# A change to a kernel

A Trainium2 kernel in raw Bass. Each change is traced through the code before it is run; then its result is given, and at the end why.

## The inputs

From the reference program:

~~~python
kernel_name = 'mk_adj_resnorm_d2_adj_128_e488b9'
_drawn_inputs = setup_inputs
def setup_inputs(seed: int = 0):
    np.random.seed(seed)
    _w = jnp.asarray
    def _rec_inputs():
        import jax
        import jax.numpy as jnp
        _gk = jax.random.key(seed)
        x = -0.000929 + 1 * jax.random.normal(jax.random.fold_in(_gk, 1), (8192, 128), jnp.float32)
        _a = jax.random.bernoulli(jax.random.fold_in(_gk, 2), 0.00390625, (8192, 8192))
        _a = jnp.logical_or(_a, jnp.swapaxes(_a, -1, -2))
        _a = jnp.logical_or(_a, jnp.eye(8192, dtype=bool))
        adj = _a.astype(jnp.int32)
        return x, adj
    x, adj = _rec_inputs()
    def _L0_gnn_setup():
        import jax
        import jax.numpy as jnp
        import numpy as np
        from jax import lax
        N = 8192
        F = 128
        CHUNK = 64
        key = jax.random.key(seed)
        kx, ka = jax.random.split(key)
        X = jax.random.normal(kx, (N, F), dtype=jnp.float32)
        adj = jax.random.randint(ka, (N, N), 0, 2, dtype=jnp.int32)
        return {'X': X, 'adj': adj}
    _L0_gnn_all = _L0_gnn_setup()
    _L0_gnn_in = {k: v for k, v in _L0_gnn_all.items() if k in ()}
    del _L0_gnn_all
    def _L1_gnn_setup():
        import jax, jax.numpy as jnp
        import numpy as np
        N = 8192
        IN = 128
        OUT = 128
        THR = 0.0001
        ALPHA = 0.2
        NEG = -1000000000.0
        key = jax.random.key(seed)
        k1, k2, k3, k4 = jax.random.split(key, 4)
        inp = jax.random.normal(k1, (N, IN), jnp.float32)
        W = jax.random.normal(k2, (IN, OUT), jnp.float32) * (1.414 * np.sqrt(2.0 / (IN + OUT)))
        a = jax.random.normal(k3, (2 * OUT, 1), jnp.float32) * (1.414 * np.sqrt(2.0 / (2 * OUT + 1)))
        adj = jax.random.randint(k4, (N, N), 0, 2, jnp.int32)
        return {'input': inp, 'W': W, 'a': a, 'adj': adj, 'M': N}
    _L1_gnn_all = _L1_gnn_setup()
    _L1_gnn_in = {k: v for k, v in _L1_gnn_all.items() if k in ('W', 'a', )}
    del _L1_gnn_all
    return {
        "x": x,
        "adj": adj,
        "L1_gnn_W": _L1_gnn_in["W"],
        "L1_gnn_a": _L1_gnn_in["a"],
    }
def setup_inputs(seed=0):
    import zlib
    import numpy as np
    out = dict(_drawn_inputs(seed))
    spreads = {}
    factors = {}
    for name, (base, spread) in spreads.items():
        noise = np.random.default_rng([zlib.crc32(name.encode()), seed]).standard_normal(out[name].shape)
        drawn = base * np.exp(spread * noise) if base else spread * noise
        out[name] = jnp.asarray(drawn.astype(out[name].dtype))
    for name, factor in factors.items():
        out[name] = (out[name] * factor).astype(out[name].dtype)
    return out
~~~

## The kernel

This version passes the check below. Parts that the changes do not touch are left out, as marked.

~~~python
from contextlib import ExitStack
import concourse.bass as bass
from concourse import mybir
P = 128
ALU = mybir.AluOpType
ACT = mybir.ActivationFunctionType
AX_X = mybir.AxisListType.X
BF16 = mybir.dt.bfloat16
F32 = mybir.dt.float32
I32 = mybir.dt.int32
BJ = P - 1
BLOCKS = 5
GROUPS = 13
NBLK = GROUPS * BLOCKS
GCOLS = BLOCKS * BJ
CHUNK = 512
TILES = CHUNK // P
PICKS = 5
FIELD = 4
MOST = 2 ** FIELD - 1
FAR = 3.0e38
BIG = 2.0 ** 96
BAD = -1.0e31
THR = 0.0001
ALPHA = 0.2
EPS = 1e-5
FLOOR = -1.0e38
NO_LOGIT = -1.0e20
TINY = 1.0e-30
FAINT = 2.0 ** -60
def resnorm_graph_kernel(nc, x, adj, W, a, out):
    N, F = x.shape
    OUT = W.shape[1]
    assert F == P and OUT == P
    CHUNKS = N // CHUNK
    START = [min(g * GCOLS, N - GCOLS) for g in range(GROUPS)]
    assert (GROUPS - 1) * GCOLS < N <= GROUPS * GCOLS
    NT = N // P
    TOTAL = CHUNKS * GROUPS
    CU = NBLK
    PIECES = 4
    PW = N // PIECES
    WIDE = 1024
    MAX_SLOTS = TOTAL * BLOCKS * BJ
    two_apart = [g % 3 for g in range(GROUPS - 1)] + [1]
    three_apart = [g % 3 for g in range(GROUPS - 1)] + [3]
    RANKS = PICKS - 1
    d_dram = nc.dram_tensor("d_scratch", (1, N), F32, kind="Internal").ap()
    pen_dram = nc.dram_tensor("pen_scratch", (N, N), BF16, kind="Internal").ap()
    ctx = ExitStack()
    with ctx:
        def sb(name, shape, dt):
            return ctx.enter_context(nc.sbuf_tensor(name, shape, dt))
        def sem(name):
            return ctx.enter_context(nc.semaphore(name))
        x_all = sb("x_all", [P, NBLK, F], F32)
        nodes = x_all[:, 0:N // F, :].rearrange("p b f -> p (b f)")
        s_all = sb("s_all", [P, NT], F32)
        ident = sb("ident", [P, P], BF16)
        identf = sb("identf", [P, P], F32)
        W_sb = sb("W_sb", [P, OUT], F32)
        a_sb = sb("a_sb", [P, 2], F32)
        half = sb("half", [P, 1], F32)
        big = sb("big", [P, 1], F32)
        ones_f = sb("ones_f", [P, 1], F32)
        low = sb("low", [P, 1], F32)
        l0 = ExitStack()
        def sb0(name, shape, dt):
            return l0.enter_context(nc.sbuf_tensor(name, shape, dt))
        parts = sb0("parts", [P, 3, NBLK, F], BF16)
        adj_i = sb0("adj_i", [P, TILES, GCOLS], I32)
        adj_b = sb0("adj_b", [P, 3, TILES, BLOCKS, P], BF16)
        adj_t = sb0("adj_t", [P, 2, CHUNK], BF16)
        code = sb0("code", [P, 4, BLOCKS, CHUNK], BF16)
# ... lines 75 to 92 left out
        low_c = sb0("low_c", [P, 4], F32)
        gone = sb0("gone", [1, 4, F], F32)
        gone_b = sb0("gone_b", [1, 3, F], BF16)
        with nc.sbuf_tensor("sel_all", [P, 4 + RANKS, BLOCKS, CHUNK], BF16) as sel_all:
            first, sel = sel_all[:, 0:4, :, :], sel_all[:, 4:4 + RANKS, :, :]
        m_acc = sb0("m_acc", [P, 2, CHUNK], F32)
        m_x = sb0("m_x", [P, 2, TILES, F], F32)
        m_y = sb0("m_y", [P, 2, TILES, F], F32)
        m_sq = sb0("m_sq", [P, F], F32)
        m_x1T = sb0("m_x1T", [P, 2, CHUNK], F32)
        m_hT = sb0("m_hT", [P, 2, CHUNK], F32)
        m_st = sb0("m_st", [P, CHUNKS, 5, TILES], F32)
        m_bad = sb0("m_bad", [1, CHUNK], F32)
        m_d = sb0("m_d", [1, 2, CHUNK], F32)
        l0.close()
        l1 = ExitStack()
        def sb1(name, shape, dt):
            return l1.enter_context(nc.sbuf_tensor(name, shape, dt))
        hid = sb1("hid", [P, NT, OUT], F32)
        dcol = sb1("dcol", [P, N], F32)
        dlow = sb1("dlow", [P, N - PW], F32)
        wts = sb1("wts", [P, 2, N], F32)
        pen = sb1("pen", [P, 3, PW], BF16)
        wT = sb1("wT", [P, 2, WIDE], F32)
        dmax4 = sb1("dmax4", [P, 2, PIECES], F32)
        cnt4 = sb1("cnt4", [P, 2, PIECES], F32)
# ... lines 119 to 121 left out
        t_e = W_sb[:, :]
        t_p = sb1("t_p", [P, F], F32)
        t_q = x_all[:, NBLK - 1, :]
        mean = sb1("mean", [P, 2], F32)
        var_all = sb1("var_all", [P, NT], F32)
        std_all = s_all
        rstd_all = var_all
        l1.close()
        ps = ctx.enter_context(nc.psum_tensor("ps", [P, 8, 512], F32))
        ps_g, ps_x, ps_c = ps[:, 0:BLOCKS, :], ps[:, 5, :], ps[:, 6, :]
        ps_t = ps[:, 7, :].bitcast(BF16)
        ps_max, ps_x1T = [ps[:, 0, :], ps[:, 1, :]], [ps[:, 2, :], ps[:, 3, :]]
        ps_h, ps_hT, ps_d, ps_hsum = ps[:, 4, :], ps[:, 5, :], ps[0:1, 6, :], ps[0:1, 7, :]
        const_step = sem("const_step")
        const_ready = sem("const_ready")
        row_clear = sem("row_clear")
        w_loaded = sem("w_loaded")
        x_loaded = [sem(f"x_loaded{g}") for g in range(GROUPS)]
        hi_ready = sem("hi_ready")
        lo_ready = sem("lo_ready")
        last_ready = sem("last_ready")
        rest_ready = sem("rest_ready")
        mid_ready = sem("mid_ready")
        low_step = sem("low_step")
        low_turned = sem("low_turned")
# ... lines 147 to 176 left out
        m_xin = [sem("m_xin0"), sem("m_xin1")]
        m_taken = sem("m_taken")
        m_turned = sem("m_turned")
        m_step = sem("m_step")
        m_added = sem("m_added")
        m_centred = sem("m_centred")
        m_squared = sem("m_squared")
        m_var = sem("m_var")
        m_std = sem("m_std")
        m_x1done = sem("m_x1done")
        m_fixed = sem("m_fixed")
        m_sdone = sem("m_sdone")
        m_x1turned = sem("m_x1turned")
        m_x1Tout = sem("m_x1Tout")
        m_hdone = sem("m_hdone")
        m_hout = sem("m_hout")
        m_ddone = sem("m_ddone")
        m_dout = [sem("m_dout0"), sem("m_dout1")]
        d_in = sem("d_in")
        pen_in = [sem("pen_in0"), sem("pen_in1"), sem("pen_in2")]
        low_ready = sem("low_ready")
        bent_ready = sem("bent_ready")
        leaky_ready = sem("leaky_ready")
        logit_ready = sem("logit_ready")
        counted = sem("counted")
        dmax_ready = sem("dmax_ready")
        shift_ready = sem("shift_ready")
        exp_done = sem("exp_done")
        thr_step = sem("thr_step")
        thr_done = sem("thr_done")
# ... lines 207 to 216 left out
        THR_STEPS = 8
        FIN = 7
        QT = NT // 4
        RUNS = N // WIDE
        HALF = RUNS // PIECES
# ... lines 222 to 225 left out
        COUNT_CREDIT = 4
        block = ctx.enter_context(nc.Block())
        def carry(eng):
            eng.sem_inc(waits_carried, 1)
        def read_picks(eng, slot):
            carry(eng)
            return eng.value_load(picks[:, slot:slot + 1, 0], min_val=0, max_val=2 ** (FIELD * BLOCKS) - 1)
        def more_of(eng, word, q):
            return eng.snap((word >> (FIELD * q)) & MOST, min_val=0, max_val=MOST)
        def rounds_of(eng, more):
            return eng.snap(more + ((more + 1) >> FIELD) * (BJ - PICKS - MOST), min_val=0, max_val=BJ - PICKS)
        @block.sync
        def _(sp):
            for s, credit in ((groups_done, 1), (picks_ready, 1), (pair_kept[0], 1), (pair_kept[1], 1),
                              (solo_kept, 1), (maxima_kept, 1), (x_maxed, 1)):
                sp.sem_inc(s, credit)
            for s, credit in ((turned, 2 * RUNS), (turned_out, 2), (mixed, 2), (counted, COUNT_CREDIT), (fin_step, 1)):
                sp.sem_inc(s, credit)
            def load_adj(c, g, t):
                sp.dma_start(adj_i[:, t, :],
                             adj[bass.ds(c * CHUNK + t * P, P), START[g]:START[g] + GCOLS]
                             ).then_inc(adj_loaded[t], 16)
            for t in range(TILES):
                load_adj(0, 0, t)
            sp.dma_start(W_sb[:, :], W).then_inc(w_loaded, 16)
            sp.dma_start(a_sb[:, :], a.rearrange("(k p) o -> p (k o)", p=P),
                         allow_slow_non_contiguous=True).then_inc(w_loaded, 16)
            def move_counts(m, slot):
                sp.wait_ge(code_ready, (m + 1) * BLOCKS)
                sp.wait_ge(picks_ready, m + 1)
                carry(sp)
                sp.dma_start(counts[:, :], code[0:1, slot, :, :]).then_inc(counts_moved, 16)
            def move_fields(m):
                sp.wait_ge(fields_made, m + 1)
                carry(sp)
                sp.dma_start(field_row[:, :], field[:, :]).then_inc(fields_moved, 16)
            def keep_pen(c, g, t):
                sp.dma_start(pen_dram[bass.ds(c * CHUNK + t * P, P), START[g]:START[g] + GCOLS], pen_o[:, t, :]
                             ).then_inc(pen_kept[t], 16)
# ... lines 265 to 274 left out
                    m = c * GROUPS + g
                    move_counts(m + 1, three_apart[(g + 1) % GROUPS])
                    for t in range(TILES):
                        sp.wait_ge(pen_made, TILES * (m + 3) + t + 1)
                        carry(sp)
                        load_adj(c if g + 4 < GROUPS else nxt, (g + 4) % GROUPS, t)
                        keep_pen(c if g + 3 < GROUPS else nxt, (g + 3) % GROUPS, t)
                        if t == 1:
                            move_fields(m + 1)
            sp.wait_ge(layer0_done, 1)
            for t in range(TILES):
                sp.wait_ge(adj_loaded[t], 16 * (TOTAL + 4))
            for c in range(CHUNKS + 2):
                if c < CHUNKS:
                    if c > 1:
                        sp.wait_ge(m_added, c - 1)
                    sp.dma_start(m_x[:, c % 2, :, :], x[c * CHUNK:(c + 1) * CHUNK, :]
                                 .rearrange("(t p) f -> p t f", p=P)).then_inc(m_xin[c % 2], 16)
                if c > 1:
                    sp.wait_ge(m_fixed, c - 1)
                    sp.dma_start(d_dram[0:1, (c - 2) * CHUNK:(c - 1) * CHUNK], m_d[:, c % 2, :]
                                 ).then_inc(m_dout[c % 2], 16)
            for par in range(2):
                sp.wait_ge(m_dout[par], 8 * CHUNKS)
            sp.wait_ge(m_x1done, CHUNKS)
            sp.wait_ge(m_sdone, CHUNKS)
            sp.wait_ge(m_hout, 2 * CHUNKS)
            sp.dma_start(dcol[:, :], d_dram.broadcast_to([P, N])).then_inc(d_in, 16)
            for t in range(TILES):
                sp.wait_ge(pen_kept[t], 16 * (TOTAL + 3))
            def load_pen(t, k):
                sp.wait_ge(counted, PIECES * t + counts_in[k])
                carry(sp)
                sp.dma_start(pen[:, pen_of[k], :], pen_dram[bass.ds(t * P, P), k * PW:(k + 1) * PW]
                             ).then_inc(pen_in[pen_of[k]], 16)
            with sp.Fori(0, NT) as t:
                for k in range(PIECES):
                    load_pen(t, k)
            for k in range(4):
                sp.wait_ge(scaled, k + 1)
                sp.dma_start(out[k * QT * P:(k + 1) * QT * P, :].rearrange("(t p) f -> p t f", p=P),
                             nodes[:, k * QT * P:(k + 1) * QT * P].rearrange("p (t f) -> p t f", f=F)
                             ).then_inc(stored, 16)
            sp.wait_ge(stored, 16 * 4)
        @block.gpsimd
        def _(pool):
            steps = [0]
            def step(ins):
                steps[0] += 1
                ins.then_inc(const_step, 1)
                pool.wait_ge(const_step, steps[0])
            step(pool.memset(adj_b[:, :, :, :, 0:1], 1.0))
            step(pool.memset(ones_f[:, :], 1.0))
            for tile in (ident, identf):
                step(pool.memset(tile[:, :], 0.0))
                step(pool.affine_select(out=tile[:, :], in_=tile[:, :], compare_op=ALU.not_equal,
                                        fill=1.0, base=0, pattern=[[-1, P]], channel_multiplier=1))
            step(pool.memset(rank_w[:, :], -1.0))
            step(pool.affine_select(out=rank_w[:, :], in_=rank_w[:, :], compare_op=ALU.is_gt,
                                    fill=0.0, base=0, pattern=[[1, P]], channel_multiplier=-1))
            step(pool.affine_select(out=rank_w[:, :], in_=rank_w[:, :], compare_op=ALU.not_equal,
                                    fill=128.0, base=0, pattern=[[-1, P]], channel_multiplier=1))
            step(pool.memset(rank_w[:, 0:1], -1.0))
            step(pool.memset(rank_w[0:1, :], 0.0))
            step(pool.memset(rank_w[0:1, 0:1], 128.0))
            step(pool.iota(code_k[:, :], pattern=[[-1, P + PICKS]], base=128, channel_multiplier=0,
# ... lines 341 to 352 left out
            step(pool.memset(big[:, :], BIG))
            pool.memset(half[:, :], BIG / 2).then_inc(const_ready, 1)
        @block.scalar
        def _(act):
# ... lines 357 to 362 left out
            def convert(m, g, t):
                act.wait_ge(adj_loaded[t], 16 * (m + 1))
                act.activation(adj_b[:, two_apart[g], t, :, 1:P],
                               adj_i[:, t, :].rearrange("p (b j) -> p b j", j=BJ),
                               ACT.Sign).then_inc(converted, 1)
                if not isinstance(m, int) or m > 0:
                    act.wait_ge(pen_kept[t], 16 * m)
                act.activation(pen_o[:, t, :], adj_i[:, t, :], ACT.Relu, bias=big[:, 0:1], scale=-BIG
                               ).then_inc(pen_made, 1)
            def take_transposed(u, j):
                act.wait_ge(t_done, u + 1)
                if not isinstance(u, int) or u > 1:
                    act.wait_ge(rank_done, u if j == 0 else u - 1)
                act.activation(adj_t[:, j % 2, :], ps_t[:, (j % 2) * CHUNK:(j % 2 + 1) * CHUNK], ACT.Square
                               ).then_inc(t_out, 1)
            def take_code(u, g, q):
                act.wait_ge(rank_done, u + 1)
                act.activation(code[:, three_apart[g], q, :], ps_c[:, :], ACT.Copy).then_inc(code_ready, 1)
                act.activation(first[:, three_apart[g], q, :], ps_c[:, :], ACT.Relu, bias=edge[:, 0:1]
                               ).then_inc(first_ready, 1)
            def sum_excess(m):
                act.wait_ge(counts_moved, 16 * (m + 1))
                act.activation(excess[:, :], counts[:, :], ACT.Relu, bias=edge[0:BLOCKS, 1:2], scale=-1.0,
                               accum_out=excess_sum[:, :]).then_inc(excess_summed, 1)
            def make_fields(m):
                act.wait_ge(excess_summed, m + 1)
                carry(act)
                act.activation(field[:, :], excess_sum[:, :], ACT.Relu, bias=field_w[:, 1:2], scale=field_w[:, 0:1]
                               ).then_inc(fields_made, 1)
            def pack_fields(m, slot):
                act.wait_ge(fields_moved, 16 * (m + 1))
                act.activation(excess[0:1, 0:BLOCKS], field_row[:, :], ACT.Copy, accum_out=word_f[:, :]
                               ).then_inc(word_summed, 1)
                act.wait_ge(word_summed, m + 1)
                act.activation(picks[:, slot, :], word_f[:, :], ACT.Relu, bias=edge[0:1, 2:3], scale=-1.0
                               ).then_inc(picks_ready, 1)
            act.wait_ge(row_clear, 1)
            def high_part(g):
                blocks = slice(g * BLOCKS, (g + 1) * BLOCKS)
                act.wait_ge(x_loaded[g], 32)
                act.activation(parts[:, 0, blocks, :], x_all[:, blocks, :], ACT.Copy).then_inc(hi_ready, 1)
            def middle_part(g):
                blocks = slice(g * BLOCKS, (g + 1) * BLOCKS)
                act.wait_ge(rest_ready, g + 1)
                act.activation(parts[:, 1, blocks, :], x_all[:, blocks, :], ACT.Copy).then_inc(mid_ready, 1)
            split = 0
            for g in range(2):
# ... lines 410 to 451 left out
            def deviations(c):
                act.wait_ge(m_var, c + 1)
                act.activation(m_st[:, c, 4, :], m_st[:, c, 3, :], ACT.Sqrt).then_inc(m_std, 1)
            def take_hidden(c):
                act.wait_ge(m_hdone, c + 1)
                act.activation(m_hT[:, c % 2, :], ps_hT, ACT.Copy).then_inc(m_hout, 1)
                act.activation(hid[:, c * TILES:(c + 1) * TILES, :], ps_h.rearrange("p (t f) -> p t f", f=OUT),
                               ACT.Copy).then_inc(m_hout, 1)
            def squares(c):
                act.wait_ge(m_centred, c + 1)
                for t in range(TILES):
                    if c > 0 or t > 0:
                        act.wait_ge(m_squared, c * TILES + t)
                    act.activation(m_sq[:, :], m_y[:, c % 2, t, :], ACT.Square, accum_out=m_st[:, c, 2, t:t + 1]
                                   ).then_inc(m_squared, 1)
            def take_x1(c):
                act.wait_ge(m_x1turned, c + 1)
                act.activation(m_x1T[:, c % 2, :], ps_x1T[c % 2], ACT.Copy).then_inc(m_x1Tout, 1)
            for i in range(CHUNKS + 4):
                if 0 <= i - 2 < CHUNKS:
                    deviations(i - 2)
                if 0 <= i - 3 < CHUNKS:
                    take_hidden(i - 3)
                if 0 <= i - 1 < CHUNKS:
                    squares(i - 1)
                if 0 <= i - 2 < CHUNKS:
                    take_x1(i - 2)
            act.wait_ge(d_in, 16)
            def bend(t, par):
                act.wait_ge(turned, RUNS * t + RUNS)
                act.activation(wts[:, par, N - PW:N], dcol[:, N - PW:N], ACT.Relu,
                               bias=s_all[:, bass.ds(t, 1)], scale=1.0 - ALPHA).then_inc(bent_ready, 1)
            def count(t, par, k):
                act.wait_ge(logit_ready, PIECES * t + k + 1)
                act.activation(pen[:, pen_of[k], :], wts[:, par, k * PW:(k + 1) * PW], ACT.Sign, bias=half[:, 0:1],
                               accum_out=cnt4[:, par, k:k + 1]).then_inc(counted, 1)
            def exps(t, par, k):
                w = wts[:, par, k * PW:(k + 1) * PW]
                act.wait_ge(shift_ready, t + 1)
                act.wait_ge(counted, PIECES * t + k + 1 + COUNT_CREDIT)
                act.activation(w, w, ACT.Exp, bias=col[:, par, 2:3],
                               accum_out=sum4[:, par, k:k + 1]).then_inc(exp_done, 1)
            def take_turned(t, j):
                J = RUNS * t + j
                act.wait_ge(turned, J + 1 + 2 * RUNS)
                act.wait_ge(mixed, J + 1)
                act.activation(wT[:, j % 2, :], ps[:, 2 * ring[j]:2 * ring[j] + 2, :].rearrange("p a b -> p (a b)"),
                               ACT.Copy).then_inc(turned_out, 1)
            def elu(t):
                act.wait_ge(fin_step, FIN * t + 3)
                act.activation(t_p[:, :], t_e, ACT.Exp).then_inc(elu_exp, 1)
# ... lines 503 to 551 left out
        def _(pe):
            pe.wait_ge(const_ready, 1)
            def transposes(u, m, g, q):
                j = g * BLOCKS + q
                if q == 0:
                    pe.wait_ge(converted, TILES * (m + 1))
                if not isinstance(u, int) or u > 1:
                    pe.wait_ge(t_out, u if j == 0 else u - 1)
                h = (j % 2) * CHUNK
                for t in range(TILES):
                    last = pe.transpose(ps_t[:, h + t * P:h + (t + 1) * P], adj_b[:, two_apart[g], t, q, :], ident[:, :])
                last.then_inc(t_done, 1)
            def ranks(u, g, q):
                j = g * BLOCKS + q
                pe.wait_ge(t_out, u + 1)
                if not isinstance(u, int) or u > 0:
                    pe.wait_ge(code_ready, u)
                    pe.wait_ge(first_ready, u)
                pe.matmul(ps_c[:, :], rank_w[:, :], adj_t[:, j % 2, :], start=True, stop=True
                          ).then_inc(rank_done, 1)
            slots = pe.alloc_register("pe_slots")
            def gather(dst, blk, picked):
                for part in range(3):
                    last = pe.matmul(dst, parts[:, part, blk, :], picked, start=(part == 0), stop=(part == 2))
                return last
# ... lines 577 to 580 left out
            def gather_first(g, k):
                nth = pe.snap(firsts, min_val=1, max_val=MAX_SLOTS)
                kept = pe.snap(slots, min_val=1, max_val=MAX_SLOTS)
                pe.wait_ge(x_first, nth)
                pe.wait_ge(x_maxed, kept)
                carry(pe)
                gather(ps_x[:, :], g * BLOCKS + k, sel_x[:, k, :]).then_inc(x_gathered, 1)
                pe.reg_add(firsts, firsts, 1)
                pe.reg_add(slots, slots, 1)
            def gather_more(more, g, k):
                with pe.If(more > 1):
                    rounds = rounds_of(pe, more)
                    with pe.Fori(1, rounds):
                        nth = pe.snap(laters, min_val=1, max_val=MAX_SLOTS)
                        kept = pe.snap(slots, min_val=1, max_val=MAX_SLOTS)
                        pe.wait_ge(x_sel, nth)
                        pe.wait_ge(x_maxed, kept)
                        carry(pe)
                        gather(ps_x[:, :], g * BLOCKS + k, sel_y[:, :]).then_inc(x_gathered, 1)
                        pe.reg_add(laters, laters, 1)
                        pe.reg_add(slots, slots, 1)
# ... lines 602 to 605 left out
            pe.wait_ge(low_step, 2)
            pe.transpose(ps_x[:, 0:P], low_p[:, :], identf[:, :]).then_inc(low_turned, 1)
            pe.wait_ge(low_step, 7)
            pe.transpose(ps_x[0:1, 0:P], low_c[:, 3:4], identf[:, :]).then_inc(low_turned, 1)
            pe.wait_ge(gone_ready, 3)
            with pe.Fori(0, CHUNKS) as c:
                for g in range(GROUPS):
# ... lines 613 to 616 left out
                    for k in range(PICKS):
# ... lines 618 to 626 left out
                        for p in range(2):
                            pe.wait_ge(pair_kept[p], b + 1)
                            for q in (2 * p, 2 * p + 1):
                                last = gather(ps_g[:, q, :], g * BLOCKS + q, picked[:, q, :])
                            last.then_inc(pair_done[p], 1)
                        if j > 0:
                            gather_more(*late)
# ... lines 634 to 640 left out
                        if j == CU - 1:
                            gather_more(*late)
            pe.wait_ge(w_loaded, 32)
            def turn_max(c):
                pe.wait_ge(m_taken, c + 1)
                for t in range(TILES):
                    last = pe.transpose(ps_max[c % 2][:, t * P:(t + 1) * P], m_acc[:, c % 2, t * P:(t + 1) * P],
                                        identf[:, :])
                last.then_inc(m_turned, 1)
            def turn_x1(c):
                pe.wait_ge(m_x1done, c + 1)
                if c > 1:
                    pe.wait_ge(m_sdone, c - 1)
                    pe.wait_ge(m_x1Tout, c - 1)
                for t in range(TILES):
                    n = c * CHUNK + t * P
                    last = pe.transpose(ps_x1T[c % 2][:, t * P:(t + 1) * P], nodes[:, n:n + P], identf[:, :])
                last.then_inc(m_x1turned, 1)
            def hidden(c):
                pe.wait_ge(m_x1Tout, c + 1)
                if c > 0:
                    pe.wait_ge(m_hout, 2 * c)
                pe.matmul(ps_hT, W_sb[:, :], m_x1T[:, c % 2, :], start=True, stop=True)
                for t in range(TILES):
                    last = pe.matmul(ps_h[:, t * P:(t + 1) * P], m_x1T[:, c % 2, t * P:(t + 1) * P], W_sb[:, :],
                                     start=True, stop=True)
                last.then_inc(m_hdone, 1)
            def scores(c):
                pe.wait_ge(m_hout, 2 * c + 1)
                if c > 0:
                    pe.wait_ge(m_fixed, c)
                pe.matmul(ps_d, a_sb[:, 1:2], m_hT[:, c % 2, :], start=True, stop=True)
                pe.matmul(ps_hsum, ones_f[:, :], m_hT[:, c % 2, :], start=True, stop=True)
                for t in range(TILES):
                    last = pe.matmul(ps_x1T[c % 2][:, t:t + 1], m_hT[:, c % 2, t * P:(t + 1) * P], a_sb[:, 0:1],
                                     start=True, stop=True)
                last.then_inc(m_ddone, 1)
            for i in range(CHUNKS + 4):
                if i < CHUNKS:
                    turn_max(i)
                if 0 <= i - 3 < CHUNKS:
                    hidden(i - 3)
                if 0 <= i - 2 < CHUNKS:
                    turn_x1(i - 2)
                if 0 <= i - 3 < CHUNKS:
                    scores(i - 3)
            po = [ps[:, 6, 0:OUT], ps[:, 7, 0:OUT]]
            def turn(t, par, j):
                pe.wait_ge(thr_done, PIECES * t + j // HALF + 1)
                pe.wait_ge(turned_out, RUNS * t + j - back[j] + 3)
                for i in range(WIDE // P):
                    b = WIDE // P * j + i
                    last = pe.transpose(ps[:, 2 * ring[j] + i // 4, (i % 4) * P:(i % 4 + 1) * P],
                                        wts[:, par, b * P:(b + 1) * P], identf[:, :])
                last.then_inc(turned, 1)
            def mix(t, par, j):
                pe.wait_ge(turned_out, RUNS * t + j + 3)
                for i in range(WIDE // P):
                    b = WIDE // P * j + i
                    last = pe.matmul(po[par], wT[:, j % 2, i * P:(i + 1) * P], hid[:, b, :],
                                     start=(b == 0), stop=(b == NT - 1))
                last.then_inc(mixed, 1)
            with pe.Fori(0, NT // 2) as i:
                for par in range(2):
# ... lines 705 to 711 left out
        def _(dve):
# ... lines 713 to 715 left out
            def last_part(g):
                blocks = slice(g * BLOCKS, (g + 1) * BLOCKS)
                dve.wait_ge(rest_ready, g + 1)
                dve.wait_ge(mid_ready, g + 1)
                dve.tensor_tensor(parts[:, 2, blocks, :], x_all[:, blocks, :], parts[:, 1, blocks, :], ALU.subtract
                                  ).then_inc(last_ready, 1)
# ... lines 722 to 739 left out
            dve.wait_ge(low_step, 3)
            dve.tensor_scalar(low_c[:, 0:1], low[:, :], -1.0, None, ALU.mult).then_inc(low_step, 1)
            dve.wait_ge(low_step, 4)
            dve.tensor_tensor(low_c[:, 1:2], low_c[:, 0:1], low[:, :], ALU.max).then_inc(low_step, 1)
            dve.wait_ge(low_step, 5)
            dve.tensor_scalar(low_c[:, 2:3], low_c[:, 1:2], 2.0 ** -8, FAINT, ALU.mult, ALU.add).then_inc(low_step, 1)
            dve.wait_ge(low_step, 6)
            dve.tensor_tensor(low_c[:, 3:4], low[:, :], low_c[:, 2:3], ALU.subtract).then_inc(low_step, 1)
# ... lines 748 to 766 left out
            def select(m, g, k):
                if k == 1:
                    dve.wait_ge(code_ready, (m + 1) * BLOCKS)
                dve.tensor_scalar(sel[:, k - 1, :, :], code[:, three_apart[g], :, :], cap_k[:, k:k + 1],
                                  128.0 - k, ALU.min, ALU.is_equal).then_inc(sel_ready, 1)
            def keep_pair(b, j, c, p):
                dve.wait_ge(pair_done[p], b + 1)
                acc, got = best[:, 2 * p:2 * p + 2, :], ps_g[:, 2 * p:2 * p + 2, :]
                if j == 0:
                    dve.wait_ge(maxima_kept, c + 1)
                    dve.tensor_copy(acc, got).then_inc(pair_kept[p], 1)
                else:
                    dve.wait_ge(pair_kept[p], b + 1)
                    dve.tensor_tensor(acc, acc, got, ALU.max).then_inc(pair_kept[p], 1)
            def keep_solo(b, j, c):
                dve.wait_ge(solo_done, b + 1)
                if j == 0:
                    dve.tensor_copy(best[:, 4, :], ps_g[:, 4, :]).then_inc(solo_kept, 1)
                else:
                    dve.wait_ge(solo_kept, b + 1)
                    dve.tensor_tensor(best[:, 4, :], best[:, 4, :], ps_g[:, 4, :], ALU.max).then_inc(solo_kept, 1)
            def select_first(slot, q):
                dve.tensor_scalar(sel_x[:, q, :], code[:, slot, q, :], cap_k[:, PICKS:PICKS + 1], 128.0 - PICKS,
                                  ALU.min, ALU.is_equal).then_inc(x_first, 1)
            def keep_extra(nth, b):
                dve.wait_ge(x_gathered, nth)
                dve.wait_ge(pair_kept[0], b + 2)
                dve.tensor_tensor(best[:, 0, :], best[:, 0, :], ps_x[:, :], ALU.max).then_inc(x_maxed, 1)
                dve.wait_ge(x_maxed, nth + 1)
                carry(dve)
            def keep_extras(more, slot, q, b):
                with dve.If(more > 0):
                    rounds = rounds_of(dve, more)
                    base = dve.snap(slots, min_val=1, max_val=MAX_SLOTS)
                    with dve.If(rounds > 1):
                        with dve.Fori(1, rounds) as e:
                            dve.wait_ge(x_gathered, base + e - 1)
                            carry(dve)
                            dve.tensor_scalar(sel_y[:, :], code[:, slot, q, :],
                                              cap_k[:, bass.ds(e + PICKS, 1)], code_k[:, bass.ds(e + PICKS, 1)],
                                              ALU.min, ALU.is_equal).then_inc(x_sel, 1)
                            keep_extra(base + e - 1, b)
                    keep_extra(base + rounds - 1, b)
# ... lines 810 to 847 left out
                dve.wait_ge(maxima_step, 2 * c + 2)
                dve.wait_ge(solo_kept, (c + 1) * CU + 1)
                dve.tensor_tensor(nodes[:, bass.ds(c * CHUNK, CHUNK)], best[:, 0, :], best[:, 4, :], ALU.max
                                  ).then_inc(maxima_kept, 1)
            dve.wait_ge(maxima_kept, CHUNKS + 1)
            dve.wait_ge(sel_ready, TOTAL * RANKS + 1)
            dve.wait_ge(first_ready, (TOTAL + 2) * BLOCKS)
            dve.sem_inc(layer0_done, 1)
            def per_row(c, stat):
                return m_st[:, c, stat, :].unsqueeze(2).broadcast_to([P, TILES, F])
            def finish_scores(c, n):
                dve.wait_ge(m_ddone, c + 1)
                dve.tensor_scalar(m_bad[:, :], ps_hsum, 0.0, BAD, ALU.is_equal, ALU.mult).then_inc(m_step, 1)
                dve.wait_ge(m_step, n + 1)
                if c > 1:
                    dve.wait_ge(m_dout[c % 2], 16 * (c // 2))
                dve.tensor_tensor(m_d[:, c % 2, :], m_bad[:, :], ps_d, ALU.add).then_inc(m_fixed, 1)
                dve.wait_ge(m_fixed, c + 1)
                dve.tensor_scalar(s_all[:, c * TILES:(c + 1) * TILES], ps_x1T[c % 2][:, 0:TILES], 1.0 - ALPHA, None,
                                  ALU.mult).then_inc(m_sdone, 1)
            def take_max(c):
                mx = nodes[:, c * CHUNK:(c + 1) * CHUNK]
                if c > 1:
                    dve.wait_ge(m_turned, c - 1)
                dve.scalar_tensor_tensor(m_acc[:, c % 2, :], mx, low[:, :], mx, ALU.is_ge, ALU.mult
                                         ).then_inc(m_taken, 1)
            def variance(c):
                dve.wait_ge(m_squared, TILES * (c + 1))
                dve.tensor_scalar(m_st[:, c, 3, :], m_st[:, c, 2, :], 1.0 / F, EPS, ALU.mult, ALU.add
                                  ).then_inc(m_var, 1)
            def centre(c, n):
                y = m_y[:, c % 2, :, :]
                dve.wait_ge(m_turned, c + 1)
                dve.wait_ge(m_xin[c % 2], 16 * (c // 2 + 1))
                if c > 1:
                    dve.wait_ge(m_x1done, c - 1)
                dve.tensor_tensor(y, ps_max[c % 2].rearrange("p (t f) -> p t f", f=F), m_x[:, c % 2, :, :],
                                  ALU.add).then_inc(m_added, 1)
                dve.wait_ge(m_added, c + 1)
                dve.tensor_reduce(m_st[:, c, 0, :], y, AX_X, ALU.add).then_inc(m_step, 1)
                dve.wait_ge(m_step, n + 1)
                dve.tensor_scalar(m_st[:, c, 1, :], m_st[:, c, 0, :], 1.0 / F, None, ALU.mult).then_inc(m_step, 1)
                dve.wait_ge(m_step, n + 2)
                dve.tensor_tensor(y, y, per_row(c, 1), ALU.subtract).then_inc(m_centred, 1)
            def scale_rows(c, n):
                dve.wait_ge(m_std, c + 1)
                dve.wait_ge(m_centred, c + 1)
                dve.reciprocal(m_st[:, c, 0, :], m_st[:, c, 4, :]).then_inc(m_step, 1)
                dve.wait_ge(m_step, n + 1)
                dve.tensor_tensor(nodes[:, c * CHUNK:(c + 1) * CHUNK].rearrange("p (t f) -> p t f", f=F),
                                  m_y[:, c % 2, :, :], per_row(c, 0), ALU.mult).then_inc(m_x1done, 1)
            steps = 0
            for i in range(CHUNKS + 4):
                if 0 <= i - 4 < CHUNKS:
                    finish_scores(i - 4, steps)
                    steps += 1
                if i < CHUNKS:
                    take_max(i)
                if 0 <= i - 2 < CHUNKS:
                    variance(i - 2)
                if 0 <= i - 1 < CHUNKS:
                    centre(i - 1, steps)
                    steps += 2
                if 0 <= i - 2 < CHUNKS:
                    scale_rows(i - 2, steps)
                    steps += 1
            dve.wait_ge(d_in, 16)
            dve.tensor_scalar(dlow[:, :], dcol[:, 0:N - PW], ALPHA, None, ALU.mult).then_inc(low_ready, 1)
            dve.wait_ge(low_ready, 1)
            def open_columns(t, par, k):
                n = PIECES * t + k
                piece = slice(k * PW, (k + 1) * PW)
                w = wts[:, par, piece]
                if k < PIECES - 1:
                    dve.wait_ge(turned, RUNS * t + HALF * (k + 1))
                    carry(dve)
                    dve.scalar_tensor_tensor(w, dcol[:, piece], s_all[:, bass.ds(t, 1)], dlow[:, piece],
                                             ALU.add, ALU.max).then_inc(leaky_ready, 1)
                else:
                    dve.wait_ge(bent_ready, t + 1)
                    carry(dve)
                    dve.scalar_tensor_tensor(w, dcol[:, piece], ALPHA, w, ALU.mult, ALU.add
                                             ).then_inc(leaky_ready, 1)
            def close_columns(t, par, k):
                n = PIECES * t + k
                w = wts[:, par, k * PW:(k + 1) * PW]
                dve.wait_ge(leaky_ready, n + 1)
                dve.wait_ge(pen_in[pen_of[k]], (32 * t + 16 * (k // 2) if pen_of[k] == 1 else 16 * t) + 16)
                carry(dve)
                dve.tensor_tensor_reduce(w, w, pen[:, pen_of[k], :], 1.0, FLOOR,
                                         ALU.subtract, ALU.max, dmax4[:, par, k:k + 1]).then_inc(logit_ready, 1)
            def row_max(t, par):
                dve.wait_ge(logit_ready, PIECES * (t + 1))
                dve.tensor_reduce(col[:, par, 0:1], dmax4[:, par, :], AX_X, ALU.max).then_inc(dmax_ready, 1)
            def shift(t, par):
                dve.wait_ge(dmax_ready, t + 1)
                dve.tensor_scalar(col[:, par, 2:3], col[:, par, 0:1], NO_LOGIT, -1.0, ALU.max, ALU.mult
                                  ).then_inc(shift_ready, 1)
            def row_step(t, n, par):
                def cl(i):
                    return col[:, par, i:i + 1]
                if n == 1:
                    dve.wait_ge(exp_done, PIECES * (t + 1))
                    dve.tensor_reduce(cl(3), sum4[:, par, :], AX_X, ALU.add).then_inc(thr_step, 1)
                elif n == 2:
                    dve.wait_ge(thr_step, THR_STEPS * t + 1)
                    dve.tensor_scalar(cl(4), cl(3), TINY, THR, ALU.max, ALU.mult).then_inc(thr_step, 1)
                elif n == 3:
                    dve.wait_ge(thr_step, THR_STEPS * t + 2)
                    dve.tensor_scalar(cl(3), cl(3), TINY, None, ALU.max).then_inc(thr_step, 1)
                elif n == 4:
                    dve.wait_ge(counted, PIECES * (t + 1) + COUNT_CREDIT)
                    dve.tensor_reduce(cl(7), cnt4[:, par, :], AX_X, ALU.add).then_inc(thr_step, 1)
                elif n == 5:
                    dve.wait_ge(thr_step, THR_STEPS * t + 3)
                    dve.reciprocal(cl(5), cl(3)).then_inc(thr_step, 1)
                elif n == 6:
                    dve.wait_ge(thr_step, THR_STEPS * t + 4)
                    dve.tensor_scalar(cl(9), cl(7), 0.5, 0.5 * N, ALU.mult, ALU.add).then_inc(thr_step, 1)
                elif n == 7:
                    dve.wait_ge(thr_step, THR_STEPS * t + 5)
                    dve.scalar_tensor_tensor(cl(6), cl(5), THR, cl(5), ALU.is_gt, ALU.mult).then_inc(thr_step, 1)
                else:
                    dve.wait_ge(thr_step, THR_STEPS * t + 7)
                    dve.tensor_tensor(cl(8), cl(6), cl(9), ALU.mult).then_inc(thr_step, 1)
            def threshold(t, par, k):
                w = wts[:, par, k * PW:(k + 1) * PW]
                if k == 0:
                    dve.wait_ge(thr_step, THR_STEPS * t + 2)
                dve.scalar_tensor_tensor(w, w, col[:, par, 4:5], w, ALU.is_ge, ALU.mult).then_inc(thr_done, 1)
            def finish(t, n, par):
                x1 = nodes[:, bass.ds(t * P, P)]
                if n == 1:
# ... lines 981 to 984 left out
                    dve.scalar_tensor_tensor(t_y[:, :], ps[:, 6 + par, 0:OUT], col[:, par, 8:9], hid[:, t, :],
                                             ALU.mult, ALU.add).then_inc(fin_step, 1)
                elif n == 2:
                    dve.wait_ge(fin_step, FIN * t + 2)
                    dve.tensor_scalar(t_e, t_y[:, :], 0.0, None, ALU.min).then_inc(fin_step, 1)
                elif n == 3:
                    dve.wait_ge(elu_exp, t + 1)
# ... lines 992 to 998 left out
                elif n == 5:
                    dve.wait_ge(fin_step, FIN * t + 5)
                    dve.tensor_scalar(mean[:, 1:2], mean[:, 0:1], 1.0 / F, None, ALU.mult).then_inc(fin_step, 1)
                elif n == 6:
                    dve.wait_ge(fin_step, FIN * t + 6)
                    carry(dve)
                    dve.tensor_scalar(x1, t_q, mean[:, 1:2], None, ALU.subtract).then_inc(fin_step, 1)
                else:
                    dve.wait_ge(fin_step, FIN * t + 7)
# ... lines 1008 to 1073 left out
            for n in range(1, FIN + 1):
                finish(NT - 1, n, 1)
            dve.wait_ge(fin_step, FIN * NT + 1)
            dve.tensor_scalar(std_all[:, :], var_all[:, :], 1.0 / F, EPS, ALU.mult, ALU.add
                              ).then_inc(end_step, 1)
# ... lines 1079 to 1081 left out
            for k in range(4):
                q = nodes[:, k * QT * P:(k + 1) * QT * P].rearrange("p (t f) -> p t f", f=F)
                dve.tensor_tensor(q, q, rstd_all[:, k * QT:(k + 1) * QT].unsqueeze(2)
                                  .broadcast_to([P, QT, F]), ALU.mult).then_inc(scaled, 1)
_INS = ["x", "adj", "L1_gnn_W", "L1_gnn_a"]
def kernel(**inputs):
# ... lines 1088 to 1092 left out
    for name in _INS:
        a = _np.ascontiguousarray(inputs[name])
        arrays[f"in_{name}"] = a
        args.append(nc.dram_tensor(f"in_{name}", a.shape, mybir.dt.from_np(a.dtype), kind="ExternalInput").ap())
    shape = inputs["x"].shape
    args.append(nc.dram_tensor("out_x", shape, F32, kind="ExternalOutput").ap())
# ... lines 1099 to 1102 left out
~~~

## The check

Each version is built for the chip and then run in the instruction-level simulator with its race detector on. The run must end, and the outputs must be finite and agree with the reference within bounds. A version can fail by a data race, a semaphore race, a deadlock, NaN or inf, wrong values, a read of memory that it has not written, or a refusal by the build. The simulator fills memory that was never written with NaN and refuses most reads of bytes that still belong to an earlier tile. The race detector takes semaphore waits and drains, with what follows from them, as order. Queue order serves between TensorE's matmuls and transposes, except in the row-tile case below; on another engine it does not order a compute instruction's write after an earlier compute instruction's read, whatever the distance. It also counts as data races, when nothing orders them, two engines on one PSUM bank and 32-partition quadrant, reads included; two matmuls from different row tiles of one tiling mode into one bank and quadrant; and two Pool instructions in which different Q7 cores both read or both write the same 16 partitions, the cores being counted from each operand's start partition. A wait on an engine's compute instruction covers its earlier compute instructions. Most reads of SBUF or PSUM bytes last written under another tensor's name are refused, padding included.

## Change 1, to the kernel above

~~~diff
--- before.py
+++ after.py
@@ -59,7 +59,7 @@
         ident = sb("ident", [P, P], BF16)
         identf = sb("identf", [P, P], F32)
         W_sb = sb("W_sb", [P, OUT], F32)
-        a_sb = sb("a_sb", [P, 2], F32)
+        a_sb = sb("a_sb", [P, 3], F32)
         half = sb("half", [P, 1], F32)
         big = sb("big", [P, 1], F32)
         ones_f = sb("ones_f", [P, 1], F32)
@@ -102,8 +102,9 @@
         m_x1T = sb0("m_x1T", [P, 2, CHUNK], F32)
         m_hT = sb0("m_hT", [P, 2, CHUNK], F32)
         m_st = sb0("m_st", [P, CHUNKS, 5, TILES], F32)
-        m_bad = sb0("m_bad", [1, CHUNK], F32)
-        m_d = sb0("m_d", [1, 2, CHUNK], F32)
+        m_bad = sb0("m_bad", [P, TILES], F32)
+        m_dcols = sb0("m_dcols", [P, NT], F32)
+        m_d = sb0("m_d", [TILES, 2, P], F32)
         l0.close()
         l1 = ExitStack()
         def sb1(name, shape, dt):
@@ -131,7 +132,7 @@
         ps_g, ps_x, ps_c = ps[:, 0:BLOCKS, :], ps[:, 5, :], ps[:, 6, :]
         ps_t = ps[:, 7, :].bitcast(BF16)
         ps_max, ps_x1T = [ps[:, 0, :], ps[:, 1, :]], [ps[:, 2, :], ps[:, 3, :]]
-        ps_h, ps_hT, ps_d, ps_hsum = ps[:, 4, :], ps[:, 5, :], ps[0:1, 6, :], ps[0:1, 7, :]
+        ps_h, ps_hT, ps_d = ps[:, 4, :], ps[:, 5, :], [ps[0:TILES, 6, 0:P], ps[0:TILES, 7, 0:P]]
         const_step = sem("const_step")
         const_ready = sem("const_ready")
         row_clear = sem("row_clear")
@@ -191,6 +192,8 @@
         m_hdone = sem("m_hdone")
         m_hout = sem("m_hout")
         m_ddone = sem("m_ddone")
+        m_dturned = sem("m_dturned")
+        m_dcopied = sem("m_dcopied")
         m_dout = [sem("m_dout0"), sem("m_dout1")]
         d_in = sem("d_in")
         pen_in = [sem("pen_in0"), sem("pen_in1"), sem("pen_in2")]
@@ -248,7 +251,7 @@
             for t in range(TILES):
                 load_adj(0, 0, t)
             sp.dma_start(W_sb[:, :], W).then_inc(w_loaded, 16)
-            sp.dma_start(a_sb[:, :], a.rearrange("(k p) o -> p (k o)", p=P),
+            sp.dma_start(a_sb[:, 0:2], a.rearrange("(k p) o -> p (k o)", p=P),
                          allow_slow_non_contiguous=True).then_inc(w_loaded, 16)
             def move_counts(m, slot):
                 sp.wait_ge(code_ready, (m + 1) * BLOCKS)
@@ -284,22 +287,27 @@
             sp.wait_ge(layer0_done, 1)
             for t in range(TILES):
                 sp.wait_ge(adj_loaded[t], 16 * (TOTAL + 4))
-            for c in range(CHUNKS + 2):
-                if c < CHUNKS:
-                    if c > 1:
-                        sp.wait_ge(m_added, c - 1)
-                    sp.dma_start(m_x[:, c % 2, :, :], x[c * CHUNK:(c + 1) * CHUNK, :]
-                                 .rearrange("(t p) f -> p t f", p=P)).then_inc(m_xin[c % 2], 16)
-                if c > 1:
-                    sp.wait_ge(m_fixed, c - 1)
-                    sp.dma_start(d_dram[0:1, (c - 2) * CHUNK:(c - 1) * CHUNK], m_d[:, c % 2, :]
-                                 ).then_inc(m_dout[c % 2], 16)
-            for par in range(2):
-                sp.wait_ge(m_dout[par], 8 * CHUNKS)
+            def spread(c):
+                sp.wait_ge(m_dout[c % 2], 16 * (c // 2 + 1))
+                part = slice(c * CHUNK, (c + 1) * CHUNK)
+                sp.dma_start(dcol[:, part], d_dram[0:1, part].broadcast_to([P, CHUNK])).then_inc(d_in, 16)
+            for i in range(CHUNKS + 3):
+                if i < CHUNKS:
+                    if i > 1:
+                        sp.wait_ge(m_added, i - 1)
+                    sp.dma_start(m_x[:, i % 2, :, :], x[i * CHUNK:(i + 1) * CHUNK, :]
+                                 .rearrange("(t p) f -> p t f", p=P)).then_inc(m_xin[i % 2], 16)
+                c = i - 2
+                if 0 <= c < CHUNKS:
+                    sp.wait_ge(m_dcopied, c + 1)
+                    sp.dma_start(d_dram[0:1, c * CHUNK:(c + 1) * CHUNK].rearrange("o (t p) -> (o t) p", p=P),
+                                 m_d[:, c % 2, :]).then_inc(m_dout[c % 2], 16)
+                if 0 <= i - 3 < CHUNKS - 1:
+                    spread(i - 3)
             sp.wait_ge(m_x1done, CHUNKS)
             sp.wait_ge(m_sdone, CHUNKS)
             sp.wait_ge(m_hout, 2 * CHUNKS)
-            sp.dma_start(dcol[:, :], d_dram.broadcast_to([P, N])).then_inc(d_in, 16)
+            spread(CHUNKS - 1)
             for t in range(TILES):
                 sp.wait_ge(pen_kept[t], 16 * (TOTAL + 3))
             def load_pen(t, k):
@@ -325,6 +333,7 @@
                 pool.wait_ge(const_step, steps[0])
             step(pool.memset(adj_b[:, :, :, :, 0:1], 1.0))
             step(pool.memset(ones_f[:, :], 1.0))
+            step(pool.memset(a_sb[:, 2:3], 1.0))
             for tile in (ident, identf):
                 step(pool.memset(tile[:, :], 0.0))
                 step(pool.affine_select(out=tile[:, :], in_=tile[:, :], compare_op=ALU.not_equal,
@@ -467,16 +476,23 @@
             def take_x1(c):
                 act.wait_ge(m_x1turned, c + 1)
                 act.activation(m_x1T[:, c % 2, :], ps_x1T[c % 2], ACT.Copy).then_inc(m_x1Tout, 1)
-            for i in range(CHUNKS + 4):
+            def copy_d(c):
+                act.wait_ge(m_dturned, c + 1)
+                if c > 1:
+                    act.wait_ge(m_dout[c % 2], 16 * (c // 2))
+                act.activation(m_d[:, c % 2, :], ps_d[c % 2], ACT.Copy).then_inc(m_dcopied, 1)
+            for i in range(CHUNKS + 5):
                 if 0 <= i - 2 < CHUNKS:
                     deviations(i - 2)
+                if 0 <= i - 5 < CHUNKS:
+                    copy_d(i - 5)
                 if 0 <= i - 3 < CHUNKS:
                     take_hidden(i - 3)
                 if 0 <= i - 1 < CHUNKS:
                     squares(i - 1)
                 if 0 <= i - 2 < CHUNKS:
                     take_x1(i - 2)
-            act.wait_ge(d_in, 16)
+            act.wait_ge(d_in, 16 * CHUNKS)
             def bend(t, par):
                 act.wait_ge(turned, RUNS * t + RUNS)
                 act.activation(wts[:, par, N - PW:N], dcol[:, N - PW:N], ACT.Relu,
@@ -650,7 +666,7 @@
             def turn_x1(c):
                 pe.wait_ge(m_x1done, c + 1)
                 if c > 1:
-                    pe.wait_ge(m_sdone, c - 1)
+                    pe.wait_ge(m_fixed, c - 1)
                     pe.wait_ge(m_x1Tout, c - 1)
                 for t in range(TILES):
                     n = c * CHUNK + t * P
@@ -667,17 +683,20 @@
                 last.then_inc(m_hdone, 1)
             def scores(c):
                 pe.wait_ge(m_hout, 2 * c + 1)
-                if c > 0:
-                    pe.wait_ge(m_fixed, c)
-                pe.matmul(ps_d, a_sb[:, 1:2], m_hT[:, c % 2, :], start=True, stop=True)
-                pe.matmul(ps_hsum, ones_f[:, :], m_hT[:, c % 2, :], start=True, stop=True)
                 for t in range(TILES):
-                    last = pe.matmul(ps_x1T[c % 2][:, t:t + 1], m_hT[:, c % 2, t * P:(t + 1) * P], a_sb[:, 0:1],
+                    last = pe.matmul(ps_x1T[c % 2][:, 3 * t:3 * t + 3], m_hT[:, c % 2, t * P:(t + 1) * P], a_sb[:, 0:3],
                                      start=True, stop=True)
                 last.then_inc(m_ddone, 1)
-            for i in range(CHUNKS + 4):
+            def turn_d(c):
+                pe.wait_ge(m_fixed, c + 1)
+                if c > 1:
+                    pe.wait_ge(m_dcopied, c - 1)
+                pe.transpose(ps_d[c % 2], m_dcols[:, c * TILES:(c + 1) * TILES], identf[:, :]).then_inc(m_dturned, 1)
+            for i in range(CHUNKS + 5):
                 if i < CHUNKS:
                     turn_max(i)
+                if 0 <= i - 5 < CHUNKS:
+                    turn_d(i - 5)
                 if 0 <= i - 3 < CHUNKS:
                     hidden(i - 3)
                 if 0 <= i - 2 < CHUNKS:
@@ -857,14 +876,12 @@
                 return m_st[:, c, stat, :].unsqueeze(2).broadcast_to([P, TILES, F])
             def finish_scores(c, n):
                 dve.wait_ge(m_ddone, c + 1)
-                dve.tensor_scalar(m_bad[:, :], ps_hsum, 0.0, BAD, ALU.is_equal, ALU.mult).then_inc(m_step, 1)
+                got = ps_x1T[c % 2][:, 0:3 * TILES].rearrange("p (t k) -> p t k", k=3)
+                tiles = slice(c * TILES, (c + 1) * TILES)
+                dve.tensor_scalar(m_bad[:, :], got[:, :, 2], 0.0, BAD, ALU.is_equal, ALU.mult).then_inc(m_step, 1)
+                dve.tensor_scalar(s_all[:, tiles], got[:, :, 0], 1.0 - ALPHA, None, ALU.mult).then_inc(m_sdone, 1)
                 dve.wait_ge(m_step, n + 1)
-                if c > 1:
-                    dve.wait_ge(m_dout[c % 2], 16 * (c // 2))
-                dve.tensor_tensor(m_d[:, c % 2, :], m_bad[:, :], ps_d, ALU.add).then_inc(m_fixed, 1)
-                dve.wait_ge(m_fixed, c + 1)
-                dve.tensor_scalar(s_all[:, c * TILES:(c + 1) * TILES], ps_x1T[c % 2][:, 0:TILES], 1.0 - ALPHA, None,
-                                  ALU.mult).then_inc(m_sdone, 1)
+                dve.tensor_tensor(m_dcols[:, tiles], m_bad[:, :], got[:, :, 1], ALU.add).then_inc(m_fixed, 1)
             def take_max(c):
                 mx = nodes[:, c * CHUNK:(c + 1) * CHUNK]
                 if c > 1:
@@ -911,7 +928,7 @@
                 if 0 <= i - 2 < CHUNKS:
                     scale_rows(i - 2, steps)
                     steps += 1
-            dve.wait_ge(d_in, 16)
+            dve.wait_ge(d_in, 16 * CHUNKS)
             dve.tensor_scalar(dlow[:, :], dcol[:, 0:N - PW], ALPHA, None, ALU.mult).then_inc(low_ready, 1)
             dve.wait_ge(low_ready, 1)
             def open_columns(t, par, k):
~~~

### Trace

1. Hunks in diff order.
 - a_sb goes from 2 to 3 columns.
 - m_bad becomes [P, TILES], m_dcols [P, NT] is new, and m_d becomes [TILES, 2, P].
 - ps_d becomes a pair in banks 6 and 7, partitions 0 to 3; ps_hsum goes.
 - Semaphores m_dturned and m_dcopied are new.
 - The a_sb DMA targets columns 0:2.
 - The sync loop is rewritten: x loads, the d store after m_dcopied, and spread(c) writing dcol in pieces with d_in.
 - Pool sets a_sb column 2.
 - ACT gains copy_d at offset 5 and d_in waits of 16 * CHUNKS.
 - PE: turn_x1 waits m_fixed instead of m_sdone, scores writes three columns per tile and loses its m_fixed wait, and turn_d comes at offset 5.
 - DVE: finish_scores is reworked and loses its waits on m_dout and m_fixed.

2. Values of a_sb. Column 2 is written by `step(pool.memset(a_sb[:, 2:3], 1.0))`. PE begins with `pe.wait_ge(const_ready, 1)`, which Pool increments after all its steps, and PE waits `w_loaded, 32` for columns 0:2. Both sources are covered. N=3 is a small moving operand in fp32, and 12 columns fit one bank.

3. Layout of d. m_dcols[p, 4c+t] holds node 512c+128t+p. The transpose gives row t, column p, in [4, 128]. The store views 512 DRAM values as (t p), so row t goes to 128t. That matches the old order. The transpose form matches the printed `pe.transpose(ps_x[0:1, 0:P], low_c[:, 3:4], identf[:, :])`. Grouping (o t) with o of size 1 resembles `p (k o)` on a. No mismatch appears.

4. Early writes of dcol. CHUNKS=16 and N=8192. In l1, hid takes 32768 bytes, so dcol covers 32768 to 65536 past the base. In l0, parts ends at 49920, adj_i at 60080, adj_b at 75456. Could a layer 0 reader of these still be active? spread(c) follows m_dout, which follows m_dcopied (ACT) and m_dturned (PE), later than those engines' layer 0 work, and sync has waited for all adj_loaded. The m_* tiles lie beyond sel_all, outside dcol. This closes.

5. PSUM. scores(c) writes bank 2 + c%2 after m_hout 2c+1, which implies take_x1(c) is finished. turn_x1(c) reuses the bank after m_fixed c-1. The m_fixed instruction of chunk c-2 comes after both other DVE reads of that bank. turn_d(c) reuses bank 6 + c%2 after m_dcopied c-1. These three orders hold.

6. Store semaphores. The d DMA of chunk c+2 is issued at sync trip c+4, and spread(c) at trip c+3 waits 16*(c//2+1), so no two stores of one parity overlap. For c=15 the final spread waits 128 on parity 1. d_in is waited only at its total, 256. No partial count is used.

7. DVE reuse of m_bad. finish_scores(c) writes m_bad after m_ddone c+1, while chunk c-1's add read it. Is there an order?
 - For c=1, PE trip 4 runs turn_x1(2), waiting m_fixed 1, before scores(1), so the order holds. The same happens up to c=14.
 - For c=15, PE trip 18 has turn_d(13), waiting m_fixed 14, then hidden(15) and scores(15). turn_x1(16) does not exist. ACT trip 18 only adds copy_d(13), again implying m_fixed 14.
 - DVE trip 18 has only finish_scores(14), and trip 19 begins with finish_scores(15). No wait that finish_scores(15)'s write of m_bad stands behind needs m_fixed 15.
 So a write after read on DVE is unordered in the last trip. It is a possible race, provided the run gets that far.

8. Progress of the sync loop in its first trips.
 - Trips 0 and 1 load x(0) and x(1).
 - Trip 2 waits m_added 1, loads x(2), and then with c=0 runs `sp.wait_ge(m_dcopied, c + 1)`, a wait for 1.
 - x(3) is issued only at trip 3, behind that wait.
 The printed credits put nothing on m_dcopied. Its only increment is in copy_d.

9. When does copy_d(0) issue? `if 0 <= i - 5 < CHUNKS: copy_d(i - 5)` places it in ACT trip 5. ACT trip 4 comes first and holds deviations(2), take_hidden(1), squares(3) and take_x1(2). squares(3) starts with `act.wait_ge(m_centred, c + 1)`, a wait for 4.

10. When does m_centred reach 4? centre(3) runs in DVE trip 4, and it has `dve.wait_ge(m_xin[c % 2], 16 * (c // 2 + 1))`, parity 1 at 32. x(1) gives 16, and the other 16 come from x(3). x(3) is behind sync's wait for m_dcopied 1.
 The cycle is sync trip 2, copy_d(0) on ACT, squares(3) on ACT, centre(3) on DVE, x(3) on sync.

11. Could another path break it? ACT takes its waits in program order, so copy_d(0) cannot pass squares(3). The PE side is blocked as well. turn_d(0) is in PE trip 5 behind turn_max(5), which waits m_taken 6. take_max(5) is in DVE trip 5, after the stuck centre(3). m_dturned therefore stays 0 too.

12. Does the same count condemn the old loop? There sync trip 2 waited m_fixed 1, from finish_scores(0) at the head of DVE trip 4. Before it DVE needs at most centre(2) in trip 3, whose x(2) was loaded before the wait. finish_scores(0) precedes centre(3) within trip 4, so the old order moved. Moving the producer to ACT trip 5 while keeping the sync offset at 2 closes the circle.

13. Ranking. The cycle in steps 8 to 11 is met on every schedule, at chunk 3 of the middle phase. The m_bad race needs chunk 15, which is never reached. Layouts, banks and aliasing raised nothing. The run is forecast to stop in a deadlock, with sync waiting on m_dcopied, ACT on m_centred, and DVE on m_xin[1].

Verdict before the run: it deadlocks (chance of passing: 3 in 100).

### Result

The version deadlocked.

~~~text
DeadlockException: Deadlock detected!
simulate(): machine quiescent with 5 timeline(s) still parked — deadlock:
  Core 0: SP waits for ACT, ACT waits for DVE, DVE waits for SP.
  The program has branches, so an instruction said to be still to come may never run.
  Core 0: SP is stuck at I-963 (DMACopy, kernel.py:303): m_dcopied (Sem181) is 0 and must be >= 1. ACT I-2405 (Activation, kernel.py:483) would add 1, but comes 7 instructions after I-2392, where ACT is stuck; 15 more instructions would add to it.
  Core 0: ACT is stuck at I-2392 (EventSemaphore, just before kernel.py:474): m_centred (Sem168) is 3 and must be >= 4. DVE I-15235 (TensorTensor, kernel.py:908) would add 1, but comes 4 instructions after I-15228, where DVE is stuck; 12 more instructions would add to it.
  Core 0: DVE is stuck at I-15228 (EventSemaphore, just before kernel.py:901): m_xin1 (Sem163) is 16 and must be >= 32. SP I-965 (DMACopy, kernel.py:298) would add 16, but comes 1 instruction after I-963, where SP is stuck; 6 more instructions would add to it.
  Core 0: PL is stuck at I-16174 (EventSemaphore, just after kernel.py:363): barrier_Pool_Activation_PE_DVE_SP_gather (Sem96) is 0 and must be >= 4. SP I-16171 (Drain, just after kernel.py:323) would add 1, but comes 74 instructions after I-963, where SP is stuck; 3 more instructions would add to it.
  ... the rest is left out
~~~

## Trying a fix

Steps 8 to 11 found this deadlock: SP holds at `m_dcopied` 0 of 1, ACT at `m_centred` 3 of 4, DVE at `m_xin1` 16 of 32. The store offset must follow `copy_d`, with its `spread` one trip later. Step 7's `m_bad` race also needs `m_fixed` before the overwrite.

~~~diff
--- before.py
+++ after.py
@@ -292,5 +292,5 @@
                 part = slice(c * CHUNK, (c + 1) * CHUNK)
                 sp.dma_start(dcol[:, part], d_dram[0:1, part].broadcast_to([P, CHUNK])).then_inc(d_in, 16)
-            for i in range(CHUNKS + 3):
+            for i in range(CHUNKS + 5):
                 if i < CHUNKS:
                     if i > 1:
@@ -298,11 +298,11 @@
                     sp.dma_start(m_x[:, i % 2, :, :], x[i * CHUNK:(i + 1) * CHUNK, :]
                                  .rearrange("(t p) f -> p t f", p=P)).then_inc(m_xin[i % 2], 16)
-                c = i - 2
+                c = i - 5
                 if 0 <= c < CHUNKS:
                     sp.wait_ge(m_dcopied, c + 1)
                     sp.dma_start(d_dram[0:1, c * CHUNK:(c + 1) * CHUNK].rearrange("o (t p) -> (o t) p", p=P),
                                  m_d[:, c % 2, :]).then_inc(m_dout[c % 2], 16)
-                if 0 <= i - 3 < CHUNKS - 1:
-                    spread(i - 3)
+                if 0 <= i - 6 < CHUNKS - 1:
+                    spread(i - 6)
             sp.wait_ge(m_x1done, CHUNKS)
             sp.wait_ge(m_sdone, CHUNKS)
@@ -877,4 +877,6 @@
             def finish_scores(c, n):
                 dve.wait_ge(m_ddone, c + 1)
+                if c > 0:
+                    dve.wait_ge(m_fixed, c)
                 got = ps_x1T[c % 2][:, 0:3 * TILES].rearrange("p (t k) -> p t k", k=3)
                 tiles = slice(c * TILES, (c + 1) * TILES)
~~~

Store c now follows x(c+5), while `copy_d(c)` needs loads only through x(c+3), so the cycle opens. Trip 20 holds store 15 and `spread(14)`; the final spread brings `d_in` to 256. Each `spread` still precedes the next store of its parity. The `m_fixed` wait orders the last `m_bad` overwrite and asks only for an earlier DVE add. The remaining risk is a fault in the new layout or aliasing that the deadlock hid; it appears small. Chance of passing: 88 in 100.

The patched version passed the check.

The run confirms that the cycle is gone and that the new layout agrees with the reference; the patched version was not run on a chip. Loads still stand behind `m_dcopied` waits: x(6), for one, is issued after the wait for 1 in sync trip 5. But `copy_d(0)` needs loads only through x(3), so none that it needs stands behind that wait. The patch cures the deadlock, moving store and `spread` three trips later. The store offset need not equal that of `copy_d`: by the code an offset of 3 is enough, as x(c+3) is then issued just before the wait for chunk c (not run). The `m_fixed` wait was not tested alone: before chunk 15 PE already orders that overwrite. Restoring `pe.wait_ge(m_fixed, c)` in `scores` would be another place for it.

## Why change 1 failed

The deciding rule is that each engine stream takes its waits in program order: an increment may stand behind waits in its own queue, but the chain of waits that it depends on must not lead back to an increment that stands, in the first queue, behind the wait that needs it. It shows in the message, where each missing increment comes after the instruction at which its own engine is stuck.

The starting kernel used the same store offset of 2, but waited for `m_fixed`, which finish_scores(0) produced at the head of DVE trip 4, before centre(3).

The Trainium skill's debugging page names an unsatisfiable set of semaphore waits as a cause of hangs, so a chip would hang too (not run).

The trace in hindsight. The forecast was right, and by the real cause: steps 8 to 11 decided it. One step is false. Step 4 says the m_* tiles "lie beyond sel_all"; sel_all's `with` has closed, so m_acc starts where sel_all started, after parts, adj_i, adj_b, adj_t, code and further tiles (some in the lines left out), so at no less than 49920 + 10160 + 15360 + 2048 + 20480 = 97968 bytes from the base. That is still outside dcol, which ends at 65536.

Step 7's m_bad race recounts correctly, but no run showed it. The starting kernel was protected by `pe.wait_ge(m_fixed, c)` in scores. The patched version keeps the single m_bad and orders its overwrite with `dve.wait_ge(m_fixed, c)`; only for chunk 15 does that wait supply an order that PE's waits do not.

To carry over. When a change moves the producer of an awaited value to a later trip of a software pipeline, recompute the trip offset of every in-order queue that waits for it, and check that nothing the producer needs, directly or through other queues, is issued behind that wait. When it also removes a wait, check single-slot scratch in the last trips, where other stages no longer run.
